# A change to a kernel

A Trainium2 kernel in Tile. Each change is traced through the code before it is run; then its result is given, and at the end why.

## The inputs

From the reference program:

~~~python
kernel_name = 'mk_gnn_resnorm_d1_gnn_r8_23a17b'
~~~

The reference program's inputs, by name, type and shape:

~~~text
x: float32 [12500, 160]
src: int32 [400000]
dst: int32 [400000]
edge_attr_4: float32 [400000, 4]
edge_attr_64: float32 [400000, 64]
node_vec1: float32 [12500, 1]
L0_gnn_lin1_ws: float32 [64, 64]
L0_gnn_lin1_wv: float32 [32, 32]
L0_gnn_fc_w1: float32 [64, 64]
L0_gnn_fc_w2: float32 [64, 224]
L0_gnn_sc_ws: float32 [64, 96]
L0_gnn_sc_wv: float32 [32, 32]
L0_gnn_lin2_ws: float32 [96, 96]
L0_gnn_lin2_wv: float32 [128, 32]
~~~

## The kernel

This version passes the check below. Parts that the changes do not touch are left out, as marked.

~~~python
import math
from contextlib import ExitStack
import concourse.bass as bass
import concourse.tile as tile
from concourse import mybir
from concourse.bass import ds
from concourse.masks import make_identity
from concourse._compat import with_exitstack
F32 = mybir.dt.float32
I32 = mybir.dt.int32
I16 = mybir.dt.int16
U8 = mybir.dt.uint8
# ... lines 13 to 17 left out
PSUM = bass.MemoryType.PSUM
P = 128
S = 64
V = 32
V3 = 3 * V
D = S + V3
# ... lines 24 to 28 left out
W = 16
Q = 4
# ... lines 31 to 33 left out
NF = 4
# ... lines 35 to 37 left out
NO = 16
NWT = 224
NPR = 2 * S + 3 * V3
ROWS = 4 * W
ROW = 4 * D
OFF_SP = (74, 67, 65, 32)
OFF_ACT = (86, 72, 70, 4)
OFF_COUNT = (0, 0)
OFF_LAST = 776
OFF_MARGIN = 2
RAWS = 25
RAW_FIRST = 30
RAW_EVERY = 30
RAW_STEPS = [RAW_FIRST + RAW_EVERY * r for r in range(RAWS)]
# ... lines 52 to 61 stand in the diff
    tc: tile.TileContext,
    x,
    xs_t,
    xv_t,
    attr,
    src,
    dst,
    dst_b,
    ea,
    es_t,
    lin1_ws,
    lin1_wv,
    fc_w1,
    fc_w2,
# ... lines 76 to 80 left out
):
    nc = tc.nc
    N = x.shape[0]
# ... lines 84 to 90 left out
    assert NP >= N - 1 + W
    consts = ctx.enter_context(tc.tile_pool(name="consts", bufs=1))
    dram = ctx.enter_context(tc.tile_pool(name="dram", bufs=1, space=bass.MemoryType.DRAM))
    h_tab = dram.tile([N, D], F32, name="h_tab")
    NG = -(-NB // NO)
# ... lines 96 to 101 left out
    rel = consts.tile([P, TT], I16, name="rel")
    rows = consts.tile([NG, NO], I32, name="rows")
    early = consts.tile([1, 1], F32, name="early")
    zero = consts.tile([P, 1], F32, name="zero")
    nc.vector.memset(zero, 0.0)
    again = consts.tile([1, 1], I32, name="again")
    redo = consts.tile([1, 1], I32, name="redo")
    loads = ctx.enter_context(tc.tile_pool(name="loads", bufs=2))
    deep = ctx.enter_context(tc.tile_pool(name="deep", bufs=4))
    ends = ctx.enter_context(ExitStack())
    ends_pool = ends.enter_context(tc.tile_pool(name="ends", bufs=1))
# ... lines 113 to 115 left out
    def quads(halves):
        out = []
        for t in range(0, max(halves), 2):
            out.append([(half, u) for half in range(2) for u in range(t, t + 2) if u < halves[half]])
# ... lines 120 to 124 left out
    if left < TT:
        assert BT <= TT - left < 2 * BT
        chunks.append((left, (BT, TT - left - BT)))
    def tile_of(c, half, u):
        if c < WIDE:
            return chunks[c][0] + half * SIDE + u
        return chunks[c][0] + u // BT * 2 * BT + half * BT + u % BT
# ... lines 132 to 137 left out
    for b in range(NB):
        j, half = place_of(b)
        assert half == len(pair_blocks.setdefault(j, []))
        pair_blocks[j].append(b)
    steps = []
    for c, (_, halves) in enumerate(chunks):
        for i, slots in enumerate(quads(halves)):
            steps.append((c, i, [(tile_of(c, half, u), half, u) for half, u in slots]))
    c, _, first_four = steps[-2]
    final = first_four + steps[-1][2]
    assert len(final) == 2 * BT - 1 and len(steps[-3][2]) == Q
# ... lines 149 to 155 left out
    steps.insert(EARLY, steps.pop(-2))
    aheads = {}
    def ahead(t):
        a0 = t // AHEAD * AHEAD
        if a0 not in aheads:
            n = min(AHEAD, TT - a0)
            idx = loads.tile([P, AHEAD], I32, name="idx")
            eat = loads.tile([P, AHEAD, 4], F32, name="eat", bufs=1)
            k = 0
            while k < n:
                g, u = divmod(a0 + k, GT)
# ... lines 167 to 176 left out
    def strided(a, k, dims):
        a = a[:, k:k + 1]
        return bass.AP(tensor=a.tensor, offset=a.offset,
# ... lines 180 to 187 left out
    def by_wide_slots(out, of, n, f):
        m = n // CT
        assert m * CT == n
        for half in range(2):
            for k in range(2):
                f(strided(out, 2 * half + k, [(CT, m), (Q, SIDE // 2)]),
                  strided(of, half * SIDE + k, [(CT, m), (2, SIDE // 2)]))
    ess = {}
    def load_chunk(c, queue=nc.sync):
# ... lines 197 to 199 left out
        es = ess[c] = loads.tile([2 * S, SIDE * P], F32, name="es")
        for half, n in enumerate(halves):
            to = es[half * S:(half + 1) * S]
            if c < WIDE:
                e0 = (t0 + half * SIDE) * P
                queue.dma_start(to, es_t[:, e0:e0 + SIDE * P])
                continue
            e0 = (t0 + half * BT) * P
            if n < BT:
                queue.dma_start(to[:, :n * P], es_t[:, e0:e0 + n * P])
# ... lines 210 to 212 left out
            queue.dma_start(
                to[:, :n * P].rearrange("c (q e) -> c q e", e=EB),
                bass.AP(tensor=full.tensor, offset=full.offset,
                        ap=[full.ap[0], [2 * EB, k], [1, EB]]))
    ident = consts.tile([P, P], F32, name="ident")
    make_identity(nc, ident)
    iota_i = ends_pool.tile([P, P], I32, name="iota_i")
    nc.gpsimd.iota(iota_i, pattern=[[1, P]], base=0, channel_multiplier=0)
    eps = consts.tile([P, 1], F32, name="eps")
    nc.vector.memset(eps, 1e-5)
    assert all(T % 6 == 0 for T in RAW_STEPS)
    raw_of = {T: r for r, T in enumerate(RAW_STEPS)}
    NC = SIDE + 2
    raw_cols = ends_pool.tile([P, RAWS, NC], I32, name="raw_cols")
    hi_of = consts.tile([P, RAWS * Q], F32, name="hi_of")
    lo_rows = consts.tile([RAWS * Q, P], F32, name="lo_rows")
    row_of = consts.tile([P, 1], F32, name="row_of")
    iota_p = consts.tile([P, P], F32, name="iota_p")
    l1v = consts.tile([V3, V3], F32, name="l1v")
    nc.vector.memset(l1v, 0.0)
    def load_raw_columns(a, b, k=0, n=NC):
        for r in range(a, b):
            t = steps[RAW_STEPS[r]][2][0][0]
            assert [u for u, _, _ in steps[RAW_STEPS[r]][2]] == [t + k for k in RAW_TILES]
        g, u = divmod(RAW_TILE0 + a * Q * RAW_EVERY + k, GT)
        assert u - (GT - Q * RAW_EVERY) * (b - a - 1) >= 0 and u + n <= GT
        of = src[g][:, u:u + n]
        nc.sync.dma_start(raw_cols[:, a:b, k:k + n],
                          bass.AP(tensor=of.tensor, offset=of.offset,
                                  ap=[of.ap[0], [P * GT - (GT - Q * RAW_EVERY), b - a], [1, n]]))
# ... lines 243 to 249 stand in the diff
    bases_row = ends_pool.tile([1, NB], I32, name="bases_row")
    whole = NB // NO
    def first_edges(b, shape):
        of = dst[0:1, BT * b:]
        return bass.AP(tensor=of.tensor, offset=of.offset,
                       ap=[[BT * NO, shape[0]], [BT, shape[1]]])
    def load_bases():
        with nc.allow_non_contiguous_dma(reason="one word per block"):
            nc.sync.dma_start(bases_row, first_edges(0, (1, NB)))
            nc.sync.dma_start(rows[:whole], first_edges(0, (whole, NO)))
            if whole < NG:
                nc.sync.dma_start(rows[whole:, :NB - whole * NO],
                                  first_edges(whole * NO, (1, NB - whole * NO)))
    U = 4
    assert U == NF and P == NF * V
    FOURS = N // (NF * P)
    ath4 = consts.tile([P, FOURS * NF], F32, name="ath4")
# ... lines 267 to 270 left out
    with tc.tile_pool(name="nodes", bufs=3) as nodes, tc.tile_pool(
        name="nodes_ps", bufs=6, space=PSUM
    ) as nps, tc.tile_pool(name="z_ps", bufs=2, space=PSUM) as zps:
        loaded = []
        def times(n, w):
            return bass.AP(tensor=w.tensor, offset=w.offset, ap=[[0, n], *w.ap])
        def load(c0):
            cn = min(CH, N - c0)
            quarters = 4 if cn == CH else 1
            assert quarters == 4 or cn <= U * P
            xa = nodes.tile([P, CH], F32, name="xa")
            nc.sync.dma_start(xa[:S, :cn], xs_t[:, c0:c0 + cn])
            nc.sync.dma_start(xa[S:, :cn], xv_t[:2 * V, c0:c0 + cn])
            xz = nodes.tile([P, U * P], F32, name="xz")
            cq = cn // quarters
            z = xv_t[2 * V:, c0:c0 + cq]
            nc.sync.dma_start(xz[:quarters * V, :cq],
                              bass.AP(tensor=z.tensor, offset=z.offset,
                                      ap=[[cq, quarters], [z.ap[0][0], V], [1, cq]]))
            loaded.append((c0, cn, quarters, cq, xa, xz))
        def load_maps():
            raw = ends_pool.tile([2 * S, NWT], F32, name="raw")
            for half in range(2):
                r = slice(half * S, (half + 1) * S)
# ... lines 295 to 297 left out
        def bases():
            base_f = ends_pool.tile([1, NB], F32, name="base_f")
            nc.vector.tensor_copy(base_f, bases_row)
            for b0 in range(0, NB, U * P):
                b1 = min(NB, b0 + U * P)
                ps = nps.tile([P, U, P], F32, name="hp").rearrange("p u c -> p (u c)")
                nc.tensor.matmul(ps[:, :b1 - b0], ones, base_f[:, b0:b1], start=True, stop=True)
                nc.scalar.copy(lo[:, b0:b1], ps[:, :b1 - b0])
# ... lines 306 to 313 left out
        at = consts.tile([P, NT], F32, name="at")
        nc.scalar.dma_start(at, attr)
        l1 = consts.tile([P, P], F32, name="l1")
# ... lines 317 to 328 left out
        ath = consts.tile([P, NT], F32, name="ath")
# ... lines 330 to 333 left out
        nc.vector.tensor_copy(spread[:, :, P - V:P], ident.rearrange("p (b k) -> p k b", k=NF))
# ... lines 335 to 342 left out
        load(starts[0])
        load_raw_columns(4, RAWS)
        for c0 in starts[1:3]:
            load(c0)
        kept_rows = []
        for r in range(RAWS):
            rg = kept.tile([P, Q, D], F32, name="raw_rows")
            for t, k in enumerate(RAW_TILES):
                nc.gpsimd.indirect_dma_start(
                    out=rg[:, t, :], out_offset=None, in_=x,
                    in_offset=bass.IndirectOffsetOnAxis(ap=raw_cols[:, r, k:k + 1], axis=0))
            kept_rows.append((r, rg))
        def store_raw(n):
            for _ in range(n):
                r, rg = kept_rows.pop(0)
# ... lines 358 to 364 left out
        scales.append((l1v, l1v, 1.0 / math.sqrt(V)))
        scs = consts.tile([S, V3], F32, name="scs")
        nc.sync.dma_start(scs, sc_ws)
        scales.append((scs, scs, 1.0 / math.sqrt(S)))
        scv = consts.tile([V3, V3], F32, name="scv")
        nc.vector.memset(scv, 0.0)
        wv3 = ends_pool.tile([V3, V], F32, name="wv3")
        nc.sync.dma_start(wv3, times(3, sc_wv))
        for i in range(3):
            r = slice(i * V, (i + 1) * V)
            scales.append((scv[r, r], wv3[r], 1.0 / math.sqrt(V)))
# ... lines 376 to 378 left out
            of_l2[name] = ends_pool.tile([P, n, w.shape[1]], F32, name=name)
            for a in range(4):
                nc.sync.dma_start(of_l2[name][a * V:(a + 1) * V],
                                  w.rearrange("(b r) c -> r b c", r=V))
        al_s = 0.25 / math.sqrt(96)
        al_v = 0.25 / math.sqrt(128)
        maps = [("s", 0, ("w1a", "w1b"), lin2_ws, 0, 0, al_s)]
        maps += [("v", 0, (f"B{i}",), lin2_wv, S, i * V, al_v) for i in range(3)]
        for i, j, l in CYC:
            maps += [("s", 1 + i, (f"C{i}",), lin2_ws, S, 0, al_s / math.sqrt(3)),
                     ("v", 1 + i, ("w2a", "w2b"), lin2_wv, 0, i * V, al_v),
                     ("v", 1 + i, (f"D{j}",), lin2_wv, S + V, l * V, -al_v / math.sqrt(2)),
                     ("v", 1 + i, (f"D{l}",), lin2_wv, S + V, j * V, al_v / math.sqrt(2))]
# ... lines 392 to 404 stand in the diff
            ps = nps.tile([P, U, P], F32, name="hp").rearrange("p u c -> p (u c)")
            nc.tensor.transpose(ps[:RAWS * Q, :P], lo_of, ident)
            nc.scalar.copy(lo_rows, ps[:RAWS * Q, :P])
        def scale():
            nc.vector.tensor_copy(iota_p, iota_i)
            part = ends_pool.tile([P, RAWS * Q], I32, name="part")
            parts = part.rearrange("p (r a b) -> p r a b", a=2, b=2)
            of = bass.AP(tensor=raw_cols.tensor, offset=raw_cols.offset,
                         ap=[raw_cols.ap[0], [NC, RAWS], [SIDE, 2], [1, 2]])
            nc.vector.tensor_scalar(parts, of, P.bit_length() - 1, None,
                                    op0=OP.logical_shift_right)
            nc.vector.tensor_copy(hi_of, part)
            nc.vector.tensor_scalar(parts, of, P - 1, None, op0=OP.bitwise_and)
            nc.vector.tensor_copy(lo_of, part)
            diagonal = ends_pool.tile([P, P], F32, name="diagonal")
            nc.vector.tensor_mul(diagonal, ident, iota_p)
# ... lines 421 to 426 left out
            for m, of, by in scales:
                nc.vector.tensor_scalar_mul(m, of, by)
        for block, c0 in enumerate(starts):
# ... lines 430 to 436 left out
            first = c0 // P
            full = cn // P
            fours = cn == CH
            assert not fours or c0 + cn <= FOURS * NF * P
            by = at4 if fours else at
            for t0 in range(0, nt, U):
# ... lines 443 to 449 left out
                nc.vector.tensor_mul(
                    ht[:, t0:t0 + k, :P], ps[:, :k],
                    by[:, first + t0:first + t0 + k, None].to_broadcast([P, k, P]))
                if t0 + k < nt <= t0 + U:
                    n = cn - full * P
                    nc.vector.tensor_scalar(ht[:n, full, :P], ps[:n, full - t0],
                                            at[:n, first + full:first + full + 1], None, op0=OP.mult)
# ... lines 457 to 464 left out
            if quarters == 4:
                nc.vector.tensor_mul(
                    ht[:, :, P:].rearrange("p (q u) c -> p u q c", q=4), pz,
                    by[:, first:first + 4 * U].rearrange("p (q u) -> p u q", q=4)[:, :, :, None]
                    .to_broadcast([P, U, 4, V]))
            else:
                nc.vector.tensor_mul(ht[:, :full, P:], pz[:, :full, 0],
                                     at[:, first:first + full, None].to_broadcast([P, full, V]))
            if cn > full * P:
                n = cn - full * P
                nc.vector.tensor_scalar(ht[:n, full, P:], pz[:n, full, 0],
                                        at[:n, first + full:first + full + 1], None, op0=OP.mult)
# ... lines 477 to 485 left out
            if block + 3 < len(starts):
                load(starts[block + 3])
# ... lines 488 to 495 left out
    def relative(out, of, b0, m):
        l = lo[:, b0:b0 + 1]
        nc.vector.tensor_tensor(
            out, of, bass.AP(tensor=l.tensor, offset=l.offset,
# ... lines 500 to 508 left out
    for t in range(T0 + by_slots(rel[:, T0:], dt[:, T0:], TT - T0,
                                 lambda o, i, b0, m: relative(o, i, T0 // BT + b0, m)), TT):
# ... lines 511 to 515 left out
    acc = sums.tile([V3, 2, NP], F32, name="acc")
    ZP = 16
    assert NP % ZP == 0
    def clear(k):
        c = slice(k * (NP // ZP), (k + 1) * (NP // ZP))
        nc.scalar.copy(acc[:, :, c], zero[:V3, :, None].to_broadcast([V3, 2, NP // ZP]))
    def hidden(pool, psum, es, halves, t0, n):
        ph = psum.tile([2 * S, Q * P], F32, name="ph", tag="misc")
        hid = pool.tile([2 * S, Q * P], F32, name="hid", bufs=3)
        ends = [max(0, min(n, m - t0)) for m in halves]
        assert ends[0] >= ends[1]
# ... lines 527 to 533 left out
    def gather(pool, idx):
        hg = pool.tile([P, Q, D], F32, name="hg")
        for t, i in enumerate(idx):
            nc.gpsimd.indirect_dma_start(
                out=hg[:, t, :], out_offset=None, in_=h_tab,
                in_offset=bass.IndirectOffsetOnAxis(ap=i, axis=0))
        return hg
    def weights(both, b, hid, slots):
        pw = both[b]
        n = len(slots)
        for t in sorted(range(n), key=lambda t: (slots[t][1], slots[t][0])):
            half, c = slots[t]
            r = slice(half * S, (half + 1) * S)
# ... lines 547 to 549 left out
    def products(pool, pw, hg, n, between=None):
        pr = pool.tile([P, Q, NPR], F32, name="pr", bufs=3)
        full = pr[:, :n, PIECE["w2a"] * V:]
        two = bass.AP(tensor=full.tensor, offset=full.offset,
                      ap=[full.ap[0], full.ap[1], [(PIECE["w1a"] - PIECE["w2a"]) * V, 2], [1, S]])
        nc.vector.tensor_mul(
            two,
            pw[:, :n, :2 * S].rearrange("p t (k c) -> p t k c", k=2),
            hg[:, :n, None, :S].to_broadcast([P, n, 2, S]))
        if between:
            between.pop(0)()
        for k, first in enumerate(("D0", "C0", "B0")):
            first = PIECE[first] * V
            nc.vector.tensor_mul(
                pr[:, :n, first:first + V3].rearrange("p t (i c) -> p t i c", i=3),
                pw[:, :n, None, 2 * S + k * V:2 * S + (k + 1) * V].to_broadcast([P, n, 3, V]),
                hg[:, :n, S:].rearrange("p t (i c) -> p t i c", i=3))
            if between:
                between.pop(0)()
        return pr
    def select(pool, r, e):
        oh = pool.tile([P, W], F32, name="oh")
        nc.vector.tensor_tensor(oh, r.to_broadcast([P, W]), iota, op=OP.is_equal)
        sel = pool.tile([P, 1, 4, W], F32, name="sel1")
        nc.vector.tensor_mul(sel, oh[:, None, None, :].to_broadcast([P, 1, 4, W]),
                             e[:, None, :, None].to_broadcast([P, 1, 4, W]))
        return sel
    sorted_eat = {}
    def by_slot(t):
        a0, _, eat = ahead(t)
        if a0 not in sorted_eat:
            n = min(AHEAD, TT - a0)
            eas = loads.tile([P, AHEAD, 4], F32, name="eas")
            if a0 + n <= WIDE * CT:
                by_wide_slots(eas, eat, n, nc.scalar.copy)
                m = n
            else:
                assert a0 >= WIDE * CT
                m = by_slots(eas, eat, n, lambda o, i, b0, m: nc.scalar.copy(o, i))
            for k in range(m, n):
                o = slot_of[a0 + k] - a0
                nc.scalar.copy(eas[:, o], eat[:, k])
            sorted_eat[a0] = eas
        return sorted_eat[a0]
    def one_hot(pw, tiles):
        n = len(tiles)
        t0 = slot_of[tiles[0][0]]
        oh = pw[:, :n, NWT:NWT + W]
        nc.vector.tensor_tensor(oh, rel[:, t0:t0 + n, None].to_broadcast([P, n, W]),
                                pw[:, 0:1, NWT + W:].to_broadcast([P, n, W]), op=OP.is_equal)
        return oh
    def select_quad(pool, oh, tiles, by=None):
        n = len(tiles)
        u = slot_of[tiles[0][0]] % AHEAD
        e = by_slot(tiles[0][0])[:, u:u + n]
        if by is not None:
            scaled = pool.tile([P, Q, 4], F32, name="scaled", bufs=1)
            nc.vector.tensor_mul(scaled, e, by[:, :, None].to_broadcast([P, Q, 4]))
            e = scaled
        sel = pool.tile([P, Q, 4, W], F32, name="sel", bufs=3)
        nc.vector.tensor_mul(
            sel[:, :n], oh[:, :, None, :].to_broadcast([P, n, 4, W]),
            e[:, :, :, None].to_broadcast([P, n, 4, W]))
        return sel
# ... lines 614 to 638 stand in the diff
        return pool.tile([V3, 2, NO, W], F32, name="os", bufs=1)
    def add(base, os, b):
        window = acc[:, :, ds(base, W)]
        nc.vector.tensor_add(window, window, os[:, :, b])
    def finish(fin, psum, t0, nt, p, most=NF):
        whole = nt if p == P else nt - 1
        fours = nt == NF and p == P and t0 % NF == 0 and t0 + nt <= FOURS * NF
        def nodes_in(a, nodes_of, n):
            if fours:
                return a[nodes_of, :].rearrange("(p t) d -> p t d", t=NF)
            return a[nodes_of, :].rearrange("(t p) d -> p t d", p=n)
        parts = [(slice(t0 * P, (t0 + whole) * P), slice(0, whole), P)] if whole else []
        if whole < nt:
            parts.append((slice((t0 + whole) * P, (t0 + whole) * P + p), slice(whole, nt), p))
        xts, held = [], []
        def load():
            xt = fin.tile([P, most, D], F32, name="xt", bufs=2)
            xts.append(xt)
            if whole < nt:
                nc.vector.memset(xt[:, whole], 0.0)
            for nodes_of, k, n in parts:
                nc.sync.dma_start(xt[:n, k], nodes_in(x, nodes_of, n))
        def turn(k):
            if not held:
                for name, shape in (("sg", [V3]), ("y", [D]), ("st", [6]), ("mv", [2]),
                                    ("rs", []), ("nm", [])):
                    held.append(fin.tile([P, NF, *shape], F32, name=name)[:, :most])
            sg, y = held[:2]
            c = (t0 + k) * P
            half = (ath4 if fours else ath)[:, t0 + k:t0 + k + 1]
            pp = psum.tile([P, 2, V3], F32, name="pp", tag="misc")
            for m in range(2):
                of = (acc[:, m, t0 * P:(t0 + NF) * P].rearrange("c (p k) -> c k p", k=NF)[:, k]
                      if fours else acc[:, m, c:c + P])
                nc.tensor.transpose(pp[:, m], of, ident[:V3, :V3])
            nc.scalar.activation(sg[:, k], pp[:, 0], AF.Tanh, scale=half)
            def rest():
                gated(pp, sg[:, k], half, xts[0][:, k], y[:, k])
# ... lines 677 to 700 left out
        return load, [lambda k=k: turn(k) for k in range(nt)] + [
            moments, root, scales, lambda: norm(0, 2), lambda: norm(2, 4), lambda: None, store]
    def gated(pp, sg, half, xt, y):
# ... lines 704 to 709 left out
        nc.vector.scalar_tensor_tensor(y[:, :S], pp[:, 0, :S], half, xt[:, :S],
                                       op0=OP.mult, op1=OP.add)
        nc.vector.scalar_tensor_tensor(
            y[:, S:].rearrange("p (c i) -> p c i", i=3),
            pp[:, 1].rearrange("p (i c) -> p c i", i=3), half,
            xt[:, S:].rearrange("p (c i) -> p c i", i=3), op0=OP.mult, op1=OP.add)
    def finish_last(fin, psum, y_pool, y_tag, t0, nt, p):
# ... lines 717 to 724 left out
        sg = fin.tile([P, NF, V3], F32, name="sg")
# ... lines 726 to 729 left out
        def turn(k):
            c = (t0 + k) * P
            pp = turned_of[k] = psum.tile([P, 2, V3], F32, name="pp", tag="misc")
            for m in range(2):
                nc.tensor.transpose(pp[:, m], acc[:, m, c:c + P], ident[:V3, :V3])
            nc.scalar.activation(sg[:, k], pp[:, 0], AF.Tanh, scale=ath[:, t0 + k:t0 + k + 1])
        def rest(k):
            half = ath[:, t0 + k:t0 + k + 1]
            pp = turned_of.pop(k)
# ... lines 739 to 744 left out
            nc.vector.scalar_tensor_tensor(y[:, k], y[:, k], half, xt[:, k], op0=OP.mult, op1=OP.add)
# ... lines 746 to 759 left out
    def finish_again(fin, late, psum, t, p):
        window = late.tile([V3, 2, NO, W], F32, name="os", bufs=1).rearrange(
            "c m n w -> c m (n w)")[:, :, :P]
        nc.vector.tensor_copy(window, acc[:, :, ds(t * P, P)])
        half = fin.tile([P, NF], F32, name="rs")[:, 0:1]
        nc.vector.tensor_copy(half, ath[:, ds(t, 1)])
# ... lines 766 to 769 left out
        pp = psum.tile([P, 2, V3], F32, name="pp", tag="misc")
        for m in range(2):
            nc.tensor.transpose(pp[:, m], window[:, m], ident[:V3, :V3])
        sg = fin.tile([P, NF, V3], F32, name="sg")[:, 0]
        nc.scalar.activation(sg, pp[:, 0], AF.Tanh, scale=half)
        y = fin.tile([P, NF, D], F32, name="y")[:, 0]
        gated(pp, sg, half, xt, y)
# ... lines 777 to 787 left out
    END = len(steps) - 14
# ... lines 789 to 791 left out
    with tc.tile_pool(
        name="fin", bufs=1
    ) as fin, tc.tile_pool(
        name="late", bufs=2
    ) as late, tc.tile_pool(name="edge", bufs=2) as edge, tc.tile_pool(name="off", bufs=1) as off_pool, tc.tile_pool(name="raw", bufs=1) as raw_pool, tc.tile_pool(name="pw_ps", bufs=1, space=PSUM) as pw_ps, tc.tile_pool(
        name="pa_ps", bufs=2, space=PSUM
    ) as pa_ps, tc.tile_pool(name="misc_ps", bufs=2, space=PSUM) as misc_ps:
# ... lines 799 to 804 left out
        def farthest(pool):
# ... lines 806 to 808 left out
            def both():
                nc.vector.tensor_scalar(far[:, 0:1], far[:, 0:1], -float(W - 1), None, op0=OP.add)
                nc.vector.tensor_scalar(far[:, 1:2], far[:, 1:2], -1.0, None, op0=OP.mult)
                nc.vector.tensor_tensor(far[:, 0:1], far[:, 0:1], far[:, 1:2], op=OP.max)
                pf = misc_ps.tile([1, P], F32, name="pf", tag="misc")
                nc.tensor.transpose(pf, far[:, 0:1], ident)
# ... lines 815 to 828 left out
        class Off:
            def __init__(self, name, engine, first, every, lead, lot, lots, count, last, last_of):
                self.name, self.engine = name, engine
                self.lot, self.lots = lot, lots
                self.steps = [first + every * k for k in range(count)]
                self.plan = [(T, range(Q), T - lead, T - OFF_MARGIN) for T in self.steps]
                start = (self.steps[-1] + every if count else OFF_LAST) - lead
                self.plan.append((EARLY, last, start, OFF_LAST))
# ... lines 837 to 839 left out
                self.flat = h_tab.bitcast(U8).rearrange("n d -> (n d)")
            def begin(self, T, slots):
                tiles = [steps[T][2][k][0] for k in slots]
                g, u = divmod(tiles[0], GT)
                if tiles == [tiles[0] + k for k in RAW_TILES] and u + NC <= GT:
                    cols = loads.tile([P, NC], I32, name="cols")
                    nc.sync.dma_start(cols, src[g][:, u:u + NC])
                    return strided(cols, 0, [(SIDE, 2), (1, 2)])
                cols = loads.tile([P, NC], I32, name="cols")[:, :Q]
                nc.vector.memset(cols, 0.0) if len(tiles) < Q else None
                k = 0
                while k < len(tiles):
                    g, u = divmod(tiles[k], GT)
# ... lines 853 to 858 left out
            def byte(self, cols):
                at_byte = loads.tile([P, Q], F32, name="at_byte", bufs=1)
# ... lines 861 to 863 left out
            def turn(self, at_byte):
                pl = misc_ps.tile([Q, P], F32, name="pl", tag="misc")
                nc.tensor.transpose(pl, at_byte, ident)
# ... lines 867 to 869 left out
            def fetch(self, T, slots, line):
# ... lines 871 to 877 left out
                def lot(at, k, p0):
# ... lines 879 to 882 left out
                    for j, v in enumerate(values):
                        row = self.engine.dma_start(
                            hs[p0 + j:p0 + j + 1, k].bitcast(U8),
                            self.flat[ds(v, ROW)].rearrange("(o d) -> o d", o=1))
# ... lines 887 to 890 left out
                def every():
                    for at, k in enumerate(slots):
# ... lines 893 to 895 left out
            def rows(self, n):
                hs, landed, name = self.of.pop(n)
# ... lines 898 to 900 left out
                tc.declare_no_dep(wait.ins, group=name,
                                  reason="it waits for the semaphore that every row adds to")
                return hs
            def prepare(self, n):
                for T, slots, start, until in self.plan:
# ... lines 906 to 911 left out
                    if n == start:
                        self.todo.append((start, until, len(slots) * P,
                                          self.fetch(T, slots, self.line), [0]))
            def step(self, n, lot):
# ... lines 916 to 924 left out
                if done[0] == total:
                    assert next(every, None) is None
                    self.todo.pop(0)
        turned_rows = {}
        attrs = {}
        def fetch_raw(n):
            if n + RAW_AHEAD in raw_of:
                T = n + RAW_AHEAD
                rg = raw_pool.tile([P, Q, D], F32, name="rg", tag="rows", bufs=1)
                nc.sync.dma_start(rg.rearrange("p t d -> p (t d)"), raw_tab[raw_of[T]])
                attrs[T] = [rg]
        def raw_stage(T, k):
            r = raw_of[T]
            def flat():
                return raw_pool.tile([P, Q * P], F32, name="flat", bufs=2)
            if k == 0:
                pb = misc_ps.tile([P, Q * P], F32, name="pb", tag="misc")
                for t in range(Q):
                    nc.tensor.matmul(pb[:, t * P:(t + 1) * P],
                                     ident[:RAWS * Q, r * Q + t:r * Q + t + 1].to_broadcast([RAWS * Q, P]),
                                     lo_rows, start=True, stop=True)
                by_lo = flat()
                nc.vector.tensor_scalar(by_lo, pb, row_of, None, op0=OP.is_equal)
                attrs[T].append(by_lo)
            elif k == 1:
                by_lo = attrs[T].pop()
                pat = misc_ps.tile([P, Q, P], F32, name="pat", tag="misc")
# ... lines 952 to 954 left out
                ae = raw_pool.tile([P, Q], F32, name="ae", bufs=1)
# ... lines 956 to 959 left out
                attrs[T].append(ae)
            elif k in (2, 3):
# ... lines 962 to 964 left out
                pt = misc_ps.tile([P, Q * P], F32, name="prt", tag="misc")
                for t in range(Q):
                    nc.tensor.transpose(pt[:m, t * P:(t + 1) * P], rg[:, t, c], ident)
                xt = flat()
                nc.scalar.copy(xt[:m], pt[:m])
                attrs[T].append(xt)
            else:
                if k == 4:
                    turned_rows[T] = raw_pool.tile([P, Q, D], F32, name="hr", tag="rows", bufs=1)
                c = slice(0, S) if k == 4 else slice(S, D)
                m = c.stop - c.start
                xt = attrs[T].pop(2)
                ph = misc_ps.tile([P, Q, m], F32, name="prh", tag="misc")
# ... lines 978 to 980 left out
                nc.scalar.copy(turned_rows[T][:, :, c], ph)
        stage_at = {}
        for T in RAW_STEPS:
            free = [n for n in range(T - RAW_AHEAD + 3, T)
                    if n % 2 and n % SB not in (MAP_STEP, MAP_STEP + 1)]
            for k, n in enumerate(free[-6:]):
                stage_at[n] = T, k
        def raw_stages(n, of):
            if n in stage_at and stage_at[n][1] in of:
                raw_stage(*stage_at[n])
        def hide(n):
            if n >= len(steps):
                return
            c, i, _ = steps[n]
            if i % 2:
                return
            load_chunk(c)
            hids[c, i // 2] = hidden(edge, misc_ps, ess[c], chunks[c][1], 2 * i, 4)
        CHN = 500
        def self_connection(c0):
# ... lines 1001 to 1007 stand in the diff
            def part(k, w):
                p = misc_ps.tile([V3, CHN], F32, name="psc", tag="misc")
                nc.tensor.matmul(p[:, :cn], w, held[k][:, :cn], start=True, stop=True)
                return lambda: nc.vector.tensor_add(acc[:, k, c0:c0 + cn], acc[:, k, c0:c0 + cn],
# ... lines 1012 to 1037 stand in the diff
                turns.clear()
                maps_due.append((n + 1, done))
        def bases_of(blocks):
            at_base = {}
            run = sorted(blocks)
            while run:
                m = 1
                while m < len(run) and run[m] == run[0] + m and run[m] % NO:
                    m += 1
                _, values = nc.values_load_multi_w_load_instructions(
                    rows[run[0] // NO:run[0] // NO + 1, run[0] % NO:run[0] % NO + m], engines=[ENG.DVE], min_val=0, max_val=N - 1,
                    skip_runtime_bounds_check_because="every entry of dst is the index of a node")
                at_base.update(zip(run[:m], values))
                run = run[m:]
# ... lines 1052 to 1058 stand in the diff
            return part, to_add
        def output(n, blocks):
            while adds:
                for a in add_up(adds[0][0]):
                    add(*a)
            part, to_add = halves_of(blocks, sums_of(late), bases_of(blocks))
            part(0)
            def rest(n):
                part(1)
                to_add(n)
            if n < END:
                rests_due.append((n + 1, rest))
            else:
                rest(n)
        assert NB % 2 == 0
        ended = set()
        added = [0] * NB
        def sum_up(n, tiles, pr, sel):
            for slot, (t, half, _) in sorted(enumerate(tiles), key=lambda k: (k[1][2], k[1][1])):
                b = t // BT
                j, of_half = place_of(b)
                assert of_half == half
                if j not in pas:
                    pas[j] = pa_ps.tile([P, 512], F32, name="pa")
                added[b] += 1
                stop = added[b] == min(BT, TT - b * BT)
                add_tile(pas[j], half, sel, slot, pr[:, slot], start=(added[b] == 1), stop=stop)
# ... lines 1086 to 1089 left out
        def add_up(n):
            if not adds or adds[0][0] > n:
                return []
            _, b, os, k, base = adds.pop(0)
            waiting.discard(b)
            return [(base, os, k)]
# ... lines 1096 to 1102 left out
        def load_job():
            if to_do:
                load, job = finish(fin, misc_ps, *to_do[0])
                load()
                loaded_job.append(job)
        def begin():
            if to_do and not turning and not doing:
                t, nt, p = to_do[0]
                end = (t + nt - 1) * P + p
                if settled(end):
                    to_do.pop(0)
                    job = loaded_job.pop()
# ... lines 1115 to 1117 left out
        with tc.manual_schedule(
            engines={ENG.PE, ENG.DVE, ENG.Activation, ENG.Pool, ENG.SP}):
            for b in range(2):
                nc.vector.tensor_copy(pw_both[b][:, 0, NWT + W:], iota)
# ... lines 1122 to 1130 left out
            pieces = list(range(0, N, CHN))
            products_due = []
            checks = farthest(late)
            by_act = Off("act", nc.scalar, *OFF_ACT, 3, OFF_COUNT[1], (0, 1), None)
            by_sp = Off("sp", nc.sync, *OFF_SP, 1, OFF_COUNT[0], (2,), by_act)
            assert [t for t, _, _ in steps[EARLY][2]] == [TT - 2, TT - 1, TT - 3]
            offs = by_sp, by_act
            of_off = {T: off for off in offs for T in off.steps}
            assert len(of_off) == len(by_sp.steps) + len(by_act.steps)
            assert not set(of_off) & set(raw_of)
            for n, (c, i, tiles) in enumerate(steps[:-2]):
# ... lines 1142 to 1151 left out
                hg = (by_act.rows(n) if n == EARLY
                      else of_off[n].rows(n) if n in of_off
                      else turned_rows.pop(n) if n in raw_of
                      else gather(deep, [index(t) for t, _, _ in tiles]))
                raw_stages(n, (0, 1))
                if products_due:
                    products_due.pop(0)()()
                pw = next_weights(hids[c, i // 2], [(half, u - i // 2 * 4) for _, half, u in tiles])
                rests = [turning.pop(0)() for _ in range(min(len(turning), 1 if n < END else 2))]
                rest = rests[0] if rests else None
                step_on = not rest and doing.pop(0) if doing and not rest else None
                if n == EARLY:
                    turn_last, rest_last, end_last = finish_last(fin, misc_ps, raw_pool, "rows",
                                                                 *last_job)
                if n == EARLY + 1:
                    assert settled((last_job[0] + 1) * P)
                    turn_last(0)
                oh = one_hot(pw, tiles)
                pr = products(edge, pw, hg, len(tiles), [lambda: None, rest or (lambda: None)])
                sel = select_quad(edge, oh, tiles, attrs.pop(n)[1] if n in raw_of else None)
                for f in rests[1:]:
                    f()
                if n == EARLY + 1:
                    rest_last(0)
                for _ in range(2 if n < END else 6):
                    for a in add_up(n):
                        add(*a)
                if step_on:
                    step_on()
                    if n >= END:
                        for f in doing[:1]:
# ... lines 1183 to 1202 stand in the diff
                if n == END:
# ... lines 1204 to 1210 stand in the diff
            nc.gpsimd.drain()
            left = [blocks for blocks in range(NB - 10, NB)]
            at_base = bases_of(left)
            def weights_of(k):
                c, i, tiles = both[k]
                return next_weights(hids[c, i // 2],
                                    [(half, u - i // 2 * 4) for _, half, u in tiles])
            def products_of(k, pw):
                tiles = both[k][2]
                oh = one_hot(pw, tiles)
                pr = products(edge, pw, hgs[k], len(tiles))
                return tiles, pr, select_quad(edge, oh, tiles)
            def add_all():
                while adds:
                    for a in add_up(adds[0][0]):
                        add(*a)
            pws = [weights_of(0)]
            after, early_ones = waits[1], waits[0]
# ... lines 1229 to 1249 stand in the diff
            part, to_add = halves_of(blocks, os, at_base, b0=first)
            part(0)
            part(1)
            rest_last(1)
            to_add(n)
            add_all()
            assert not waiting and not pas and len(ended) == NB
            turn_last(2)
            rest_last(2)
            end_last()
        with tc.If(n_redo > 0):
            n_again = nc.values_load(again[0:1, 0:1], min_val=0, max_val=G)
            for t in range(BT):
                nc.sync.dma_start(of_tile[0].rearrange("(b t) -> b t", t=BT)[:, t:t + 1],
                                  first_edges(0, (1, NB)).rearrange("o b -> b o"))
            with tc.For_i(0, n_again, 1) as g, tc.For_i(0, GT, 1) as k:
                t = g * GT + k
                idx = loads.tile([P, 1], I32, name="idx1", bufs=1)
                nc.sync.dma_start(idx, src[ds(g, 1), :, ds(k, 1)].rearrange("o p t -> p (o t)"))
                eat = loads.tile([P, 4], F32, name="eat1", bufs=1)
                nc.sync.dma_start(eat, ea[ds(g, 1), :, ds(k, 1)].rearrange("o p t k -> p (o t k)"))
                base0 = loads.tile([P, 1], I32, name="base1", bufs=1)
                nc.sync.dma_start(base0, of_tile[0:1, ds(t, 1)].to_broadcast([P, 1]))
                to = loads.tile([P, 1], I32, name="to1", bufs=1)
                nc.sync.dma_start(to, dst[:, ds(t, 1)])
                line = loads.tile([1, P], I32, name="line1", bufs=1)
                with nc.allow_non_contiguous_dma(reason="one tile's destinations"):
                    nc.sync.dma_start(line, dst[:, ds(t, 1)].rearrange("p o -> o p"))
                ends = loads.tile([1, 2], I32, name="ends1", bufs=1)
                for k, op in enumerate((OP.min, OP.max)):
                    nc.vector.tensor_reduce(ends[:, k:k + 1], line, AX.X, op)
                nc.sync.dma_start(least, ends[:, 0:1])
                low = loads.tile([P, 1], I32, name="low1", bufs=1)
                nc.sync.dma_start(low, least.to_broadcast([P, 1]))
                es = loads.tile([2 * S, SIDE * P], F32, name="es")
                nc.sync.dma_start(es[:S, :P], es_t[:, ds(t * P, P)])
                hid = hidden(edge, misc_ps, es, (1, 0), 0, 1)
# ... lines 1287 to 1289 left out
                had = edge.tile([P, 2], F32, name="had", bufs=1)
                nc.vector.tensor_tensor(r, to, base0, op=OP.subtract)
                nc.vector.tensor_scalar(had[:, 0:1], r, 0.0, None, op0=OP.is_ge)
                nc.vector.tensor_scalar(had[:, 1:2], r, float(W), float(2 * NP), op0=OP.is_lt,
                                        op1=OP.mult)
                nc.vector.tensor_mul(had[:, 0:1], had[:, 0:1], had[:, 1:2])
                nc.vector.tensor_tensor(r, to, low, op=OP.subtract)
                nc.vector.tensor_add(r, r, had[:, 0:1])
                first = nc.values_load(ends[0:1, 0:1], min_val=0, max_val=N - 1)
                last = nc.values_load(ends[0:1, 1:2], min_val=0, max_val=N - 1)
                with tc.For_i(first, last + 1, W) as base:
                    base = nc.s_assert_within(
                        base, 0, N - 1, skip_runtime_bounds_check_because="it is at most `last`")
# ... lines 1303 to 1316 stand in the diff
                finish_again(fin, late, misc_ps, t, P)
            finish_again(fin, late, misc_ps, tiles_of_nodes - 1, last_job[2])
_WEIGHTS = ["lin1_ws", "lin1_wv", "fc_w1", "fc_w2", "sc_ws", "sc_wv", "lin2_ws", "lin2_wv"]
def kernel(**inputs):
    import numpy as _np
    import concourse.bacc as _bacc
    import concourse.tile as _tile
    from concourse import mybir as _mybir
    from concourse.bass_utils import run_bass_kernel_spmd as _run
    def given(name):
        return _np.asarray(inputs[name])
    x, src, dst = given("x"), given("src"), given("dst")
    n, e = x.shape[0], src.shape[0]
    nt = -(-(n - 1 + W) // P)
# ... lines 1331 to 1333 left out
    laid = {
        "x": x,
        "xs_t": x[:, :S].T,
        "xv_t": x[:, S:].reshape(n, V, 3).transpose(2, 1, 0).reshape(V3, n),
# ... lines 1338 to 1347 left out
    for name, a in laid.items():
        a = _np.ascontiguousarray(a)
        arrays[f"in_{name}_dram"] = a
        args.append(nc.dram_tensor(f"in_{name}_dram", a.shape, _mybir.dt.from_np(a.dtype),
                                   kind="ExternalInput").ap())
    args.append(nc.dram_tensor("out_0_dram", x.shape, F32, kind="ExternalOutput").ap())
# ... lines 1354 to 1357 left out
~~~

## The check

Each version is built for the chip and then run in the instruction-level simulator with its race detector on. The run must end, and the outputs must be finite and agree with the reference within bounds. A version can fail by a data race, a semaphore race, a deadlock, NaN or inf, wrong values, a read of memory that it has not written, or a refusal by the build. The simulator fills memory that was never written with NaN and refuses most reads of bytes that still belong to an earlier tile. Tile gives a tile its slot at its first write; tiles of one tag take their slots in the order in which the code first writes them, while other ready work may be reordered; a deadlock over slots is found when the kernel is built.

## Change 1, to the kernel above

~~~diff
--- before.py
+++ after.py
@@ -52,10 +52,11 @@
 RAW_TILES = (0, 1, SIDE, SIDE + 1)
 RAW_TILE0 = Q * RAW_FIRST
 RAW_AHEAD = 18
-MAP_STEP = 4
+MAP_STEP = 2
 CYC = [(i, (i + 1) % 3, (i + 2) % 3) for i in range(3)]
 PIECE = {k: n for n, k in enumerate(
-    ("w2a", "w2b", "D0", "D1", "D2", "C0", "C1", "C2", "w1a", "w1b", "B0", "B1", "B2"))}
+    ("w2a", "w2b", "C0", "C1", "C2", "B0", "B1", "B2", "w1a", "w1b", "D0", "D1", "D2"))}
+PAIRS = -(-len(PIECE) // 2)
 @with_exitstack
 def gnn_kernel(
     ctx: ExitStack,
@@ -243,7 +244,7 @@
     w1 = consts.tile([2 * S, 2 * S], F32, name="w1")
     nc.vector.memset(w1, 0.0)
     w2 = consts.tile([2 * S, NWT], F32, name="w2")
-    l2 = consts.tile([P, 11, V3], F32, name="l2")
+    l2 = consts.tile([P, 12, V3], F32, name="l2")
     nc.vector.memset(l2, 0.0)
     share = ends_pool.tile([1, NB], I32, name="share")
     nc.gpsimd.iota(share, pattern=[[RATE, NB]], base=0, channel_multiplier=0)
@@ -392,13 +393,13 @@
         terms = {}
         for to, part, pieces, w, r0, c0, by in maps:
             for k, piece in enumerate(pieces):
-                four, at_p = divmod(PIECE[piece], 4)
-                m = terms.setdefault((to, part, four), len(terms))
-                at_r = at_p * V
+                two, at_p = divmod(PIECE[piece], 2)
+                m = terms.setdefault((to, part % 2, two), len(terms))
+                at_r = at_p * S + part // 2 * V
                 r = l2[at_r:at_r + V, m, c0:c0 + w.shape[1]]
                 of = of_l2["w2s" if w is lin2_ws else "w2v"]
                 scales.append((r, of[at_r:at_r + V, r0 // V + k], by))
-        assert len(terms) == 11
+        assert len(terms) == 12
         iota = iota_p[:, :W]
         lo_of = ends_pool.tile([P, RAWS * Q], F32, name="lo_of")
         def turn_lo():
@@ -614,25 +615,22 @@
     def add_tile(pa, half, sel, t, pr, start, stop):
         nc.tensor.matmul(pa[half * ROWS:(half + 1) * ROWS, :NPR],
                          sel[:, t].rearrange("p k w -> p (k w)"), pr, start=start, stop=stop)
-    def turned(psum, sa, tt, t3, b, n, beside=nc.scalar.copy):
-        pt = psum.tile([P, 512], F32, name="pt", tag="misc")
-        k = n * ROWS
-        for four in range(4):
-            c = min(P, NPR - four * P)
-            nc.tensor.transpose(pt[:c, four * P:four * P + k], sa[:k, four * P:four * P + c],
-                                ident[:k, :k])
-        by = pt.rearrange("c (f b k n) -> c f k b n", f=4, b=2, k=4)
-        nc.scalar.copy(tt[:, :6, b:b + n].rearrange("c (f k) b n -> c f k b n", f=2),
-                       by[:, :2, 1:, :n])
-        beside(tt[:, 6, b:b + n], by[:, 2, 0, :n])
-        beside(t3[:, b:b + n], by[:V, 3, 0, :n])
-    def second(psum, tt, t3, nb, os, k, b0=0):
+    def turned(pa, tr, b, n):
+        for half in range(n):
+            rows_of = pa[half * ROWS:(half + 1) * ROWS, :NPR].rearrange("r (m c) -> r m c", c=V)
+            for k in range(2):
+                m = (len(PIECE) + 1 - k) // 2
+                of = rows_of[:, k:k + 1]
+                of = bass.AP(tensor=of.tensor, offset=of.offset,
+                             ap=[of.ap[0], [2 * of.ap[1][0], m], of.ap[2]])
+                nc.vector.transpose(tr[k * S:(k + 1) * S, b + half, :m], of)
+    def second(psum, tr, nb, os, k, b0=0):
         po = psum.tile([V3, NO, W], F32, name="po", tag="misc")
         of = [key for key in terms if key[0] == "sv"[k]]
-        for n, (to, part, four) in enumerate(of):
-            assert part and four < 2 or not part and four >= 2
-            a, b = (tt[:, four * 3 + part - 1 if part else 6], P) if four < 3 else (t3, V)
-            nc.tensor.matmul(po[:, :nb], l2[:b, terms[to, part, four]], a[:, b0:b0 + nb],
+        for n, (to, part, two) in enumerate(of):
+            b = P if two < len(PIECE) // 2 else S
+            nc.tensor.matmul(po[:, :nb], l2[:b, terms[to, part, two]],
+                             tr[:b, b0:b0 + nb, two, part * W:(part + 1) * W],
                              start=(n == 0), stop=(n == len(of) - 1))
         nc.scalar.copy(os[:, k, b0:b0 + nb], po[:, :nb])
     def sums_of(pool):
@@ -1001,7 +999,7 @@
             cn = min(CHN, N - c0)
             held = []
             def load(of, rows):
-                xc = loads.tile([V3, CHN], F32, name="xc", bufs=1)[:rows]
+                xc = raw_pool.tile([P, Q * P], F32, name="flat", bufs=2)[:rows]
                 nc.sync.dma_start(xc[:, :cn], of[:, c0:c0 + cn])
                 held.append(xc)
                 return lambda: None
@@ -1012,26 +1010,22 @@
                                                     p[:, :cn])
             def pause():
                 return lambda: None
-            return [lambda: load(xs_t, S), *[pause] * 9, lambda: part(0, scs),
-                    lambda: load(xv_t, V3), *[pause] * 9, lambda: part(1, scv)]
+            return [lambda: load(xs_t, S), *[pause] * 7, lambda: part(0, scs),
+                    lambda: load(xv_t, V3), *[pause] * 7, lambda: part(1, scv)]
         pas = {}
         tts = {}
         turns = []
-        maps_due, rests_due, turns_due, adds = [], [], [], []
+        slot0 = [0]
+        maps_due, rests_due, adds = [], [], []
         def due(queue, n):
             out = []
             while queue and queue[0][0] <= n:
                 out.append(queue.pop(0)[1:])
             return out
         def close(j, n):
-            sa = late.tile([P, NPR], F32, name="sa")
-            nc.scalar.copy(sa, pas.pop(j)[:, :NPR])
-            turns_due.append((n + (2 if n < END else 1), j, sa))
-        def turn_blocks(n, j, sa, beside=nc.scalar.copy, b0=0):
-            if not turns and not b0:
-                tts[0] = late.tile([P, 7, NO, W], F32, name="tt", bufs=1)
-                tts[1] = late.tile([V, NO, W], F32, name="t3", bufs=1)
-            turned(misc_ps, sa, tts[0], tts[1], b0 + len(turns), 2, beside)
+            if not turns and not slot0[0]:
+                tts[0] = late.tile([P, NO, PAIRS, V], F32, name="tr", bufs=1)
+            turned(pas.pop(j), tts[0], slot0[0] + len(turns), 2)
             turns.extend(pair_blocks[j])
             if len(turns) == NO or NB - 2 * j - 2 in (10, 4, 0):
                 done = list(turns)
@@ -1052,7 +1046,7 @@
             return at_base
         def halves_of(blocks, os, at_base, b0=0):
             def part(k):
-                second(misc_ps, tts[0], tts[1], len(blocks), os, k, b0)
+                second(misc_ps, tts[0], len(blocks), os, k, b0)
             def to_add(n):
                 adds.extend((n + (2 if n < END else 1), b, os, b0 + k, at_base[b])
                             for k, b in enumerate(blocks))
@@ -1183,20 +1177,18 @@
                             doing.pop(0)()
                 begin()
                 waits.append((tiles, pr, sel))
+                for rest_of, in due(rests_due, n):
+                    rest_of(n)
                 while n <= EARLY and len(waits) > (2 if n < END else 1):
                     sum_up(n, *waits.pop(0))
                 by_act.step(n, 0)
                 hide(n + 4)
                 by_act.step(n, 1)
                 raw_stages(n, (2, 3, 4, 5))
-                for rest_of, in due(rests_due, n):
-                    rest_of(n)
                 for blocks, in due(maps_due, n):
                     map_steps.append(n)
                     assert n >= END or n % SB == MAP_STEP
                     output(n, blocks)
-                for j, sa in due(turns_due, n):
-                    turn_blocks(n, j, sa)
                 by_act.step(n, 2)
                 if n % 30 == 0 and pieces:
                     products_due.extend(self_connection(pieces.pop(0)))
@@ -1204,7 +1196,7 @@
                     n_redo = nc.values_load(redo[0:1, 0:1], min_val=0, max_val=1)
             assert not pieces and not products_due
             assert not to_do and not turning and not doing, (to_do, turning, doing)
-            assert not adds and not maps_due and not rests_due and not turns_due
+            assert not adds and not maps_due and not rests_due
             n += 1
             both = steps[-2:]
             hgs = [gather(deep, [index(t) for t, _, _ in tiles]) for _, _, tiles in both]
@@ -1229,21 +1221,17 @@
             sum_up(n, *after)
             sum_up(n, *early_ones)
             pws.append(weights_of(1))
-            for j, sa in due(turns_due, n + 1):
-                turn_blocks(n, j, sa)
             add_all()
             os = sums_of(late)
             (blocks,), = due(maps_due, n + 1)
             part, to_add = halves_of(blocks, os, at_base)
-            first = len(blocks)
+            first = slot0[0] = len(blocks)
             sum_up(n, *products_of(0, pws[0]))
             sum_up(n, *products_of(1, pws[1]))
             part(0)
             part(1)
             to_add(n)
             add_all()
-            for j, sa in due(turns_due, n + 1):
-                turn_blocks(n, j, sa, nc.vector.tensor_copy, b0=first)
             assert settled((last_job[0] + 2) * P)
             turn_last(1)
             (blocks,), = due(maps_due, n + 1)
@@ -1303,14 +1291,11 @@
                     pa = pa_ps.tile([P, 512], F32, name="pa")
                     sel = select(late, r, eat)
                     add_tile(pa, 0, sel, 0, pr[:, 0], start=True, stop=True)
-                    sa = late.tile([P, NPR], F32, name="sa")
-                    nc.scalar.copy(sa[:ROWS], pa[:ROWS, :NPR])
-                    tt = late.tile([P, 7, NO, W], F32, name="tt", bufs=1)
-                    t3 = late.tile([V, NO, W], F32, name="t3", bufs=1)
-                    turned(misc_ps, sa, tt, t3, 0, 1)
+                    tr = late.tile([P, NO, PAIRS, V], F32, name="tr", bufs=1)
+                    turned(pa, tr, 0, 1)
                     os = sums_of(late)
                     for k in range(2):
-                        second(misc_ps, tt, t3, 1, os, k)
+                        second(misc_ps, tr, 1, os, k)
                     add(base, os, 0)
                     nc.vector.tensor_scalar_add(r, r, -float(W))
             with tc.For_i(0, tiles_of_nodes - 1, 1) as t:
~~~

### Trace

1. The diff, hunk by hunk.
- Constants: `MAP_STEP` goes 4 to 2, `PIECE` is reordered, `PAIRS` = 7 is new.
- `l2`: 11 terms become 12.
- `terms`: the key is now (to, part % 2, two) and the row is `at_p * S + part // 2 * V`.
- `turned`: PE transposes plus ACT copies become four DVE transposes, PSUM `pa` to SBUF `tr`. `second` reads `tr`.
- `self_connection`: `xc` leaves `loads` for the `flat` tag of `raw_pool` (2 slots), and 9 pauses become 7.
- `close`: turns at once; `sa`, `tt`, `t3`, `turns_due` go; `slot0` and `tr` (1 slot) come.
- Main loop: `rests_due` moves ahead of `sum_up`.
- The tail and the redo loop follow the same shape.

2. Do the products still land where `PIECE` says? NPR = 2*64 + 3*96 = 416 = 13*32. w2a,w2b are 0,1; C0..C2 are 2..4; B0..B2 are 5..7; w1a,w1b are 8,9; D0..D2 are 10..12. `two` steps (8 - 0)*32 = 256 and covers 64 columns at 0 and at 256. The loop over ("D0", "C0", "B0") looks each position up, and each triple is contiguous. All 13 pieces are written.

3. Is the transposed layout what `terms` expects? A row of `pa` is half*64 + comp*16 + w. The Trainium skill gives the VectorE transpose as independent 32x32 blocks. For 64 input rows, block row 0 holds comps 0,1 and block row 1 holds comps 2,3. The output partition is k*64 + (comp//2)*32 + c, and the free position is (piece//2, (comp%2)*16 + w). `at_r = at_p * S + part // 2 * V` and `part * W` with part reduced mod 2 agree.

4. Does the count reach 12? For s: (0,4), then C0 part 1 (1,1), C1 part 2 (0,1), C2 part 3 (1,2), giving 4. For v: B0 (0,2), B1 and B2 (0,3); w2 parts 1,3 (1,0) and part 2 (0,0); D1 part 1 (1,5), D2 part 1 (1,6), D2 part 2 (0,6), D0 part 2 (0,5), and part 3 D0,D1 again (1,5). That gives 8. The total 12 matches the assert and the tile. Within (v,1,5), D1/part 1 is at row 64, D0/part 3 at 32, D1/part 3 at 96, so none overlap. `of_l2` is replicated at four 32-row offsets, so source rows exist.

5. Is any part of `tr` read unwritten? k=0 writes m = 14//2 = 7 pairs on partitions 0..63; k=1 writes 13//2 = 6 on 64..127. Pair 6 on the upper half stays unwritten, and `b = P if two < len(PIECE) // 2 else S` contracts only 64 rows there. Other unused rows meet zeros from the `l2` memset and hold finite sums. In the redo loop only block 0 is written and nb = 1 reads only it.

6. Are the new operands legal? The input is fp32 PSUM, [64, 7 or 6, 32], step 64; the output is fp32 SBUF, start 0 or 64. VectorE may read PSUM, and there is one tensor input. The strided AP ends at column 12*32 + 31 = 415 for k=0 and 383 for k=1. The matmul rhs is [128, nb, 16], at most 256 columns in a bank. Starts are 0 or 64, so each 32-row block maps whole. The Trainium skill does not say that fp32 is barred from this transpose.

7. Can a new `tr` replace the old one before `second` has read it? Printed facts give BT: `final` has at most two steps' tiles, EARLY has 3, and halves (3, 2) yield 4 + 1 = 5 = 2*BT - 1, so BT = 3. With SIDE = 12, a wide chunk has 6 steps; pair 0 ends in step i=1, pair 1 in i=2, pair 2 in i=4, pair 3 in i=5. Sixteen blocks take 12 steps, consistent with SB = 12. With the lag of 2, the eighth close falls at n = 11 + 2 = 13, residue 1, so maps are due at 14, residue 2 = `MAP_STEP`. The old path was 13 + 2 + 1 = 16, residue 4. Both agree with the assert.

8. At n = 14 `sum_up` runs before `output`, but handles tile step 12 (i=0), which closes nothing. At n = 15 it handles step 13 (i=1), which closes and first-writes the next `tr`. The moved `rests_due` loop emits `part(1)` of the old one first in that step. All readers of the old tile thus precede the new write in code order, and no DVE/PE cycle over the slot arises.

9. Does the END transition break that? Let L = len(steps), END = L-14. EARLY = L-4 fits two entries left in `waits`. Tile steps L-16 (i=4) and L-15 (i=5) are both summed at END, two closes; the next close is two steps later, after any map. A group ending at tile L-18 closes at n = L-16, maps at L-15, and rests at L-14 ahead of the close. The 10-remaining boundary closes tile L-9 at n = L-8, maps at L-7, and n = L-7 sums tile L-8 (i=0). No overlap.

10. The tail: `after` (i=4) closes the pair that leaves 4, so maps hold 6 blocks. `early_ones` only opens the last pair. Then `slot0[0]` = 6 is set before `products_of(0)` closes a pair into slots 6,7 and `products_of(1)` closes into 8,9. No new tile is made, since `slot0[0]` is nonzero. `part` with b0=0 reads 0..5, later b0=6 reads 6..9. At most two `pa` are live: the closed one has its DVE readers ahead.

11. Does `xc` on the `flat` tag starve the raw stages? `products_due` starts at n = 30m+1: load +1, part +9, load +10, part +18. For T = 30(m+1), odd steps from T-15 omit residue 3. For T residue 6, six remain: T-13, -11, -9, -7, -5, -1. For residue 0 the last six also start at T-13 = 30m+17. At +17 `by_lo` and the second `xc` fill the two slots. `by_lo` is read at +19 and `xc` at +18, so `xt` at +21 and the next one both fit. The last `xt` is read at T-1, before the load at T+1. The order closes without a cycle. Only [:rows, :cn], cn at most 500 of 512, is written and read.

12. Space: `tr` 14336 and `l2` +384, against `tt` 7168, `t3` 1024, `sa` 3328 and `xc` 2000. Net +1200 bytes per partition. The total cannot be formed, as pools are partly left out. PSUM loses `pt` from `misc`.

13. Weighing: layout, counts, slot order and tail indices all agree. The riskiest access is the DVE write into single-slot `tr` at n = 15, closed by the `rests_due` loop placed before `sum_up`. Leftover doubt is the unseen space total and the transpose builder's checks. The forecast is a pass.

Verdict before the run: it passes the check (chance of passing: 80 in 100).

### Result

The version passed the check. It also gave the right result on a Trainium2 chip.

## Why change 1 passed

A near version read memory that it had not written, or went out of bounds:

~~~text
RuntimeError: Attempt to read data for sbuf tensor tr_1531 (id: 168) accessed memory that's potentially conflicting with
  - tr_1043 (line 1027, id: 118)
~~~

From that version to this one:

~~~diff
--- before.py
+++ after.py
@@ -1178,4 +1178,6 @@
                 begin()
                 waits.append((tiles, pr, sel))
+                for rest_of, in due(rests_due, n):
+                    rest_of(n)
                 while n <= EARLY and len(waits) > (2 if n < END else 1):
                     sum_up(n, *waits.pop(0))
@@ -1184,6 +1186,4 @@
                 by_act.step(n, 1)
                 raw_stages(n, (2, 3, 4, 5))
-                for rest_of, in due(rests_due, n):
-                    rest_of(n)
                 for blocks, in due(maps_due, n):
                     map_steps.append(n)
~~~

In `halves_of`, `part` calls `second(misc_ps, tts[0], len(blocks), os, k, b0)`, so `tts[0]` is looked up when `part` runs, not when `output` queues `rest`. `part(0)` runs in `output`; before END, `part(1)` waits in `rests_due` for the next step. `close` now turns a pair at once inside `sum_up`, and its first pair of a group rebinds `tts[0]` to a new one-slot `tr`.

With the trace's inferred layout (SIDE 12, not printed), `output` runs at n = 14 and both `part(1)` and the next rebinding close fall at n = 15. Placing `for rest_of, in due(rests_due, n)` ahead of `sum_up` lets `part(1)` see the old, full tile.

The near version differs only there: `sum_up` came first. `part(1)` then looked up the new tile, in which only the first pair's two blocks were written, and read the whole group's range. The message says so: a read for `tr_1531` met bytes of `tr_1043`, the earlier tile in the same slot. The rule is the code's lookup time plus the checker's refusal of bytes of an earlier tile.

The version passed the simulator and, separately, gave the right result on the chip; no chip run of the near version is shown.

The trace in hindsight. Step 8 decided it: it picked the line that matters and placed `part(1)` before the rebinding close at n = 15. It guarded against a "DVE/PE cycle over the slot", but the near failure was a different one: `part(1)` would have read the new tile, because `tts[0]` is looked up late. That mechanism is missing.

Step 11's "`xt` at +21" holds only for T residue 6 mod 12 (T-9): with T residue 0, T-9 is skipped, so the first `xt` is at T-7, which is +23. The slots still fit.

Step 7's "so BT = 3" does not follow from the printed facts: halves (4, 3) give 4 + 3 = 7 = 2*4 - 1 as well. Steps 7 to 11 rest on BT, SIDE, SB or EARLY and the chunk layout, values inferred since their lines are left out. The pass settles the space total and the builder's acceptance of the fp32 DVE transpose.

To carry over. When a change makes a producer rebind a shared holder such as `tts[0]` earlier, check every deferred closure that looks the holder up at call time, and whether it runs before the rebinding in the same step.
